# A change to a kernel

A Trainium2 kernel in Tile. Each change is traced through the code before it is run; then its result is given, and at the end why.

## The inputs

The reference program's inputs, by name, type and shape:

~~~text
x: float32 [2708, 128]
adj: float32 [2708, 2708]
L0_gnn_W: float32 [128, 128]
L0_gnn_b: float32 [128]
L1_gnn_Wq: float32 [1024, 128]
L1_gnn_Wk: float32 [1024, 128]
L1_gnn_Wv: float32 [1024, 128]
L1_gnn_Wo: float32 [128, 1024]
L2_gnn_W_n: float32 [128, 128]
L2_gnn_b_n: float32 [128]
L2_gnn_W_c: float32 [128, 128]
L2_gnn_b_c: float32 [128]
L2_gnn_gamma: float32 [128]
L2_gnn_beta: float32 [128]
L3_gnn_weight: float32 [128, 128]
L3_gnn_bias: float32 [128]
L3_gnn_w1: float32 [128, 256]
L3_gnn_b1: float32 [128]
~~~

## The kernel

This version passes the check below. Parts that the changes do not touch are left out, as marked.

~~~python
from contextlib import ExitStack
from itertools import chain
import concourse.bass as bass
import concourse.tile as tile
from concourse import mybir
from concourse.masks import make_identity
from concourse._compat import with_exitstack
FP = mybir.dt.float32
AF = mybir.ActivationFunctionType
ALU = mybir.AluOpType
AX = mybir.AxisListType
PSUM = bass.MemoryType.PSUM
DRAM = bass.MemoryType.DRAM
P = 128
BF = mybir.dt.bfloat16
BK = 512
HEAD = 8
GRP = 4
SLOT = 32
KS = 16
SEG = 5
CAND = 8 * SEG
ROOM = (16, 9, 8, 7, 7, 7, 6, 6, 6, 5, 5, 5, 5, 4, 4, 4, 4, 3, 3, 3, 2, 2)
STAY = 8
I32 = mybir.dt.int32
# ... lines 26 to 56 left out
):
    nc = tc.nc
    N, C = x.shape
    assert C == P
    HD = wq.shape[0]
    assert HD == C * HEAD
    KC = HD // P
    NG = C // GRP
    rows = _cuts(N, P)
    NT = len(rows)
    NF = N // P
    REM = N - NF * P
    cols = _cuts(N, BK)
    NC = len(cols)
# ... lines 71 to 73 left out
    const = ctx.enter_context(tc.tile_pool(name="const", bufs=1))
    keep = ctx.enter_context(tc.tile_pool(name="keep", bufs=1))
    dram = ctx.enter_context(tc.tile_pool(name="dram", bufs=1, space=DRAM))
    ident = const.tile([P, P], FP, name="ident")
    make_identity(nc, ident)
    ones = const.tile([P, P], FP, name="ones")
    nc.gpsimd.memset(ones, 1.0)
    eps = const.tile([P, 1], FP, name="eps")
    nc.gpsimd.memset(eps, EPS)
    x_sb = keep.tile([P, NT, C], FP, name="x_sb")
    deg = keep.tile([P, NT], FP, name="deg")
# ... lines 85 to 90 left out
    for t, (r0, _) in enumerate(rows):
# ... lines 92 to 100 left out
    ovf = keep.tile([1, 1], I32, name="ovf")
# ... lines 102 to 108 left out
    def neighbours(t, sz, a, pool, seg0, at48):
        cv = pool.tile([P, 2, CAND], FP, name="n_cv")
        ci = pool.tile([P, CAND], I32, name="n_ci")
        for i, (c0, w) in enumerate(segs):
            nc.vector.max(cv[:sz, 0, 8 * i : 8 * i + 8], a[:sz, c0 : c0 + w])
        yield
        for i, (c0, w) in enumerate(segs):
# ... lines 116 to 119 left out
        for i in range(0, KS, 8):
            v = nval[:sz, t, i : i + 8]
            src = cv[:sz, i // 8]
# ... lines 123 to 155 left out
    def load_rows(eng, dst, src):
        if NF:
            eng.dma_start(dst[:, :NF], src[: NF * P].rearrange("(t p) c -> p t c", p=P))
        if REM:
            eng.dma_start(dst[:REM, NF], src[NF * P :])
    def store_rows(eng, dst, src):
        if NF:
            eng.dma_start(dst[: NF * P].rearrange("(t p) c -> p t c", p=P), src[:, :NF])
        if REM:
            eng.dma_start(dst[NF * P :], src[:REM, NF])
    load_rows(nc.sync, x_sb, x)
    def row_of(pool, src, name):
        r = pool.tile([1, src.shape[0]], FP, name=name)
        nc.sync.dma_start(r, src.rearrange("(o c) -> o c", o=1))
        return r
# ... lines 171 to 174 left out
    def transposed(pool, work, ps, src, name):
        r, c = src.shape
        nr, ncc = r // P, c // P
        nat = work.tile([P, nr, c], FP, name=f"{name}_nat", tag="w_nat")
        nc.sync.dma_start(nat, src.rearrange("(t p) c -> p t c", p=P))
        dst = pool.tile([P, ncc, r], FP, name=name)
        for j in range(ncc):
            for i0, iw in _cuts(nr, 4):
                pt = ps.tile([P, BK], FP, name="w_ps", tag="tr")
                for i in range(iw):
                    nc.tensor.transpose(
                        pt[:, i * P : (i + 1) * P], nat[:, i0 + i, j * P : (j + 1) * P], ident
                    )
                nc.vector.tensor_copy(dst[:, j, i0 * P : (i0 + iw) * P], pt[:, : iw * P])
        return dst
    def norm_relu(pool, ps, name):
        h = pool.tile([P, NT, C], FP, name=f"h_{name}")
        hT = pool.tile([C, N], FP, name=f"hT_{name}")
        mv = pool.tile([P, NT, 2], FP, name=f"mv_{name}")
        nc.gpsimd.memset(mv, 1.0)
        for t, (_, sz) in enumerate(rows):
            st = pool.tile([P, nc.vector.BN_STATS_DIM], FP, name="ln_st", tag="ln_st", bufs=3)
            nc.vector.bn_stats(st[:sz], x_sb[:sz, t])
            nc.vector.bn_aggr(mv[:sz, t], st[:sz])
        rstd = pool.tile([P, NT], FP, name=f"rstd_{name}")
        nc.scalar.activation(rstd, mv[:, :, 1], AF.Sqrt, bias=eps)
        nc.vector.reciprocal(rstd, rstd)
        for t, (_, sz) in enumerate(rows):
            nc.vector.tensor_scalar(
                h[:sz, t], x_sb[:sz, t], mv[:sz, t, 0:1], rstd[:sz, t : t + 1],
                ALU.subtract, ALU.mult,
            )
            nc.scalar.activation(h[:sz, t], h[:sz, t], AF.Relu)
        for t0, tw in _cuts(NT, 4):
            pt = ps.tile([P, BK], FP, name="ln_ps", tag="tr")
            s0 = rows[t0][0]
            w = rows[t0 + tw - 1][0] + rows[t0 + tw - 1][1] - s0
            for t in range(tw):
                sz = rows[t0 + t][1]
                nc.tensor.transpose(
                    pt[:, t * P : t * P + sz], h[:sz, t0 + t], ident[:sz, :sz]
                )
            nc.vector.tensor_copy(hT[:, s0 : s0 + w], pt[:, :w])
        return h, hT
    pre = ExitStack()
    bp = pre.enter_context(tc.tile_pool(name="l01", bufs=1))
    hT = bp.tile([C, N], FP, name="hT")
    with ExitStack() as ph:
        lp = ph.enter_context(tc.tile_pool(name="l0", bufs=1))
# ... lines 224 to 226 left out
        tp = ph.enter_context(tc.tile_pool(name="l0_adjT", bufs=STAY))
        ps = ph.enter_context(tc.tile_pool(name="l0_ps", bufs=3, space=PSUM))
        pm = ph.enter_context(tc.tile_pool(name="l0_pm", bufs=2, space=PSUM))
        pa = ph.enter_context(tc.tile_pool(name="l0_pa", bufs=1, space=PSUM))
        def weight_turned(src, name):
            nat = ap.tile([P, KC, C], FP, name=f"{name}_nat", tag="a_nat")
            nc.sync.dma_start(nat, src.rearrange("(t p) c -> p t c", p=P))
            dst = bp.tile([P, HD], FP, name=name)
# ... lines 235 to 243 left out
        def rows_of_adj(t):
            r0, sz = rows[t]
# ... lines 246 to 248 left out
        def turned(t, a, both):
            sz = rows[t][1]
            at = tp.tile([P, NT, P], FP, name="a_tr")
            for m0, mw in _cuts(NT, 4):
                pt = ps.tile([P, 4, P], FP, name="a_ps", tag="tr")
                whole = sum(rows[m0 + m][1] == P for m in range(mw))
                for m in range(mw):
                    c0, cw = rows[m0 + m]
# ... lines 257 to 268 left out
        mv = lp.tile([P, NT, 2], FP, name="mv_0")
        nc.gpsimd.memset(mv, 1.0)
        with tc.manual_schedule():
# ... lines 272 to 280 left out
            rstd = lp.tile([P, NT], FP, name="rstd_0")
# ... lines 282 to 284 left out
                pt = ps.tile([P, BK], FP, name="ln_ps", tag="tr")
# ... lines 286 to 334 left out
            for i, t in enumerate(order):
                r0, sz = rows[t]
# ... lines 337 to 348 left out
                if t in early:
                    found.append(neighbours(t, sz, a, np_, seg0, at48))
# ... lines 351 to 354 left out
                seen.append(t)
# ... lines 356 to 360 left out
            for t in stay:
                nc.vector.scalar_tensor_tensor(
                    x_sb[:, t], sums0[t // 4][:, t % 4], dinv[:, t : t + 1], x_sb[:, t],
                    ALU.mult, ALU.add,
# ... lines 365 to 367 left out
            def normed_rows(t0, tw):
                hg = hp.tile([P, 4, C], FP, name="h_1", bufs=2)
                for t in range(t0, t0 + tw):
                    sz = rows[t][1]
                    st = hp.tile([P, nc.vector.BN_STATS_DIM], FP, name="ln_st")
                    nc.vector.bn_stats(st[:sz], x_sb[:sz, t])
                    nc.vector.bn_aggr(mv[:sz, t], st[:sz])
                yield
                r = rs1[:, t0 : t0 + tw]
                nc.scalar.activation(r, mv[:, t0 : t0 + tw, 1], AF.Sqrt, bias=eps)
                yield
                nc.vector.reciprocal(r, r)
                for t in range(t0, t0 + tw):
                    sz = rows[t][1]
                    nc.vector.tensor_scalar(
                        hg[:sz, t - t0], x_sb[:sz, t], mv[:sz, t, 0:1], rs1[:sz, t : t + 1],
                        ALU.subtract, ALU.mult,
                    )
                for t in range(t0, t0 + tw):
                    sz = rows[t][1]
                    nc.scalar.activation(hg[:sz, t - t0], hg[:sz, t - t0], AF.Relu)
                yield
                pt = ps.tile([P, BK], FP, name="ln_ps", tag="tr")
                s0 = rows[t0][0]
                w = rows[t0 + tw - 1][0] + rows[t0 + tw - 1][1] - s0
                for t in range(t0, t0 + tw):
                    sz = rows[t][1]
                    o = (t - t0) * P
                    nc.tensor.transpose(pt[:, o : o + sz], hg[:sz, t - t0], ident[:sz, :sz])
                nc.scalar.copy(hT[:, s0 : s0 + w], pt[:, :w])
                yield
            def norm(n):
                for _ in range(n):
                    while normed and next(normed[0], "done") == "done":
                        normed.pop(0)
            groups = _cuts(NT, 4)
            while groups and sum(groups[0]) <= STAY:
                normed.append(normed_rows(*groups.pop(0)))
            def product(t):
                sz = rows[t][1]
                at = there.pop(t)
                po = pm.tile([P, C], FP, name="l0_o", tag="mm")
                for m, (_, mz) in enumerate(rows):
# ... lines 411 to 414 left out
            def added(t, po):
                sz = rows[t][1]
                nc.vector.scalar_tensor_tensor(
                    x_sb[:sz, t], po[:sz], dinv[:sz, t : t + 1], x_sb[:sz, t],
                    ALU.mult, ALU.add,
                )
                if groups and sum(groups[0]) == t + 1:
                    normed.append(normed_rows(*groups.pop(0)))
            def positive(t):
                at = there.pop(t)
                for i, a in enumerate((at[:, :NF], at[:REM, NF:])):
                    n = a.shape[0]
                    nc.scalar.activation(
                        junk[:n, : a.shape[1] * P].rearrange("p (t c) -> p t c", c=P),
                        a, AF.Relu, scale=-1.0, accum_out=below[:n, 2 * t + i : 2 * t + i + 1],
# ... lines 430 to 432 left out
            for t in range(STAY, NT):
                if t + 3 < NT:
                    nat.append(rows_of_adj(t + 3))
                a = nat[t - STAY]
                sz = rows[t][1]
                if t not in early:
                    found.append(neighbours(t, sz, a, np_, seg0, at48))
                    look(2)
                there[t] = turned(t, a, False)
                if t - STAY + 1 < STAY:
                    positive(t - STAY + 1)
                nc.scalar.activation(
                    junk[:sz], a[:sz], AF.Relu, scale=-1.0,
                    accum_out=below[:sz, 2 * t : 2 * t + 1],
                )
                if t > STAY:
                    pos[t - 1] = product(t - 1)
                if t - 2 in pos:
                    added(t - 2, pos.pop(t - 2))
                look(3)
                norm(2)
            pos[NT - 1] = product(NT - 1)
            added(NT - 2, pos.pop(NT - 2))
            while found:
                look(1)
# ... lines 458 to 463 stand in the diff
    qkv_d = dram.tile([N * (P - 1) + NT * P, QKV], FP, name="qkv_d")
    o_d = dram.tile([N * P, HEAD], FP, name="o_d")
    q_n = dram.tile([NT * P, C, HEAD], FP, name="q_n")
    kv_n = dram.tile([NT * P, C, 2 * HEAD], FP, name="kv_n")
    more_n = dram.tile([NT * P, C, VW], FP, name="more_n")
    o_g = dram.tile([NG, P, GRP * NT * VW], FP, name="o_g")
    WHOLE = N // NT
    LEFT = N - WHOLE * NT
    assert WHOLE < P and 0 < LEFT < NT
    def load_group(eng, dst, g):
        for i in range(GRP):
            r0 = (g * GRP + i) * N
            eng.dma_start(
                dst[:, i].rearrange("p t k -> p (t k)"),
                qkv_d[r0 : r0 + P * NT].rearrange("(p t) k -> p (t k)", t=NT),
            )
    def store_group(eng, g, src):
        flat = o_d[g * GRP * N : (g + 1) * GRP * N].rearrange("(i n) k -> i n k", n=N)
        even = WHOLE // 16 * 16
        for p0, p1, nt in ((0, even, NT), (even, WHOLE, NT), (WHOLE, WHOLE + 1, LEFT)):
            eng.dma_start(
                flat[:, p0 * NT : p0 * NT + (p1 - p0) * nt].rearrange(
                    "i (p t) k -> p i (t k)", t=nt
                ),
                src[p0:p1, :, :nt].rearrange("p i t k -> p i (t k)"),
            )
    def store_nodes(eng, dst, src):
        eng.dma_start(dst.rearrange("(p t) k -> p t k", t=NT), src)
    top = keep.tile([P, 4], FP, name="top")
    most2 = keep.tile([P, 2, C], FP, name="most2")
    x1_d = dram.tile([N, C], FP, name="x1_d")
    store_rows(nc.sync, x1_d, x_sb)
    def in_order(pool, ps):
        B = KS + 1
        cnt = pool.tile([P, NT], FP, name="s_cnt")
        on = pool.tile([P, NT, KS], FP, name="s_on")
        nc.vector.tensor_scalar(on, nval, 0.0, None, ALU.is_gt)
        nc.vector.reduce_sum(cnt, on, axis=AX.X)
        ki = pool.tile([P, B, NT], I32, name="s_ki")
        nc.gpsimd.iota(ki, pattern=[[-1, B], [0, NT]], base=KS, channel_multiplier=0)
        ui = pool.tile([P, P], I32, name="s_ui")
        nc.gpsimd.iota(ui, pattern=[[1, P]], base=0, channel_multiplier=-1)
# ... lines 506 to 508 left out
        nc.vector.tensor_scalar(up, up, 0.0, None, ALU.is_gt)
        is_in = pool.tile([P, B, NT], FP, name="s_in")
        nc.vector.tensor_copy(is_in, ki)
        nc.vector.tensor_tensor(
            is_in, is_in, cnt[:, None].to_broadcast([P, B, NT]), ALU.is_equal
# ... lines 514 to 517 left out
        pt = ps.tile([P, BK], FP, name="s_tot", tag="tr")
        nc.tensor.matmul(pt[:, :W], ones, flat_in, start=True, stop=True)
# ... lines 520 to 522 left out
        pt = ps.tile([P, BK], FP, name="s_pre", tag="tr")
# ... lines 524 to 529 left out
        while w < W:
            nc.vector.tensor_copy(b[:, :w], a[:, :w])
            nc.vector.tensor_tensor(b[:, w:], a[:, w:], a[:, : W - w], ALU.add)
# ... lines 533 to 535 left out
        nc.vector.tensor_tensor(a, a, pre, ALU.add)
        nc.vector.tensor_tensor(a, a, flat_in, ALU.mult)
        place = pool.tile([P, NT], FP, name="s_place")
        nc.vector.reduce_sum(
            place, a.rearrange("p (b t) -> p t b", t=NT), axis=AX.X
        )
        at = pool.tile([P, NT], I32, name="s_at")
        nc.vector.tensor_copy(at, place)
        yield
        for t, (_, sz) in enumerate(rows):
            nc.gpsimd.indirect_dma_start(
                out=list_d,
                out_offset=bass.IndirectOffsetOnAxis(ap=at[:sz, t : t + 1], axis=0),
                in_=rec[:sz, t],
                in_offset=None,
# ... lines 551 to 553 left out
    with ExitStack() as ph:
        lp = ph.enter_context(tc.tile_pool(name="l1p", bufs=1))
        so = ph.enter_context(tc.tile_pool(name="l1p_so", bufs=1))
        op = ph.enter_context(tc.tile_pool(name="l1o", bufs=1))
        ps = ph.enter_context(tc.tile_pool(name="l1p_ps", bufs=2, space=PSUM))
        pm = ph.enter_context(tc.tile_pool(name="l1p_pm", bufs=6, space=PSUM))
# ... lines 560 to 563 left out
        with tc.manual_schedule():
# ... lines 565 to 567 left out
            sort = in_order(so, ps)
            n = 0
            for t, (r0, sz) in enumerate(rows):
                ot = ots[t % 3]
                for i in range(3):
                    scale = (C**-0.5, 1.0, 1.0)[i]
# ... lines 574 to 612 left out
    def project_out(both, turn_bank, sum_bank, woT, t):
        r0, sz = rows[t]
# ... lines 615 to 619 left out
        pt = turn_bank()
# ... lines 621 to 642 left out
    with ExitStack() as ph:
        lp = ph.enter_context(tc.tile_pool(name="l1_c", bufs=1))
# ... lines 645 to 647 left out
        sm = ph.enter_context(tc.tile_pool(name="l1_sm", bufs=2))
# ... lines 649 to 656 left out
        cw = lp.tile([P, NT, KS], FP, name="c_w")
# ... lines 658 to 735 left out
        def prepare(g, got):
# ... lines 737 to 751 left out
            part = sm.tile([P, GRP, VW], FP, name="v_part")
# ... lines 753 to 808 left out
        def sorted_rows():
# ... lines 810 to 814 left out
            for t, room in enumerate(ROOM):
                c0 = min(room, KS - 1)
# ... lines 817 to 823 left out
        S = 1
        def from_neighbours():
# ... lines 826 to 829 left out
            todo = [(t, s0, w) for t in range(NT) for s0, w in _cuts(ROOM[t], S)]
            qs, kvs, cs, accs, dens = {}, {}, {}, {}, {}
            c_two = ps_c.tile([P, 2, S, C], FP, name="c_c")
            done = []
            def load(b):
                t, s0, w = todo[b]
                r0, sz = rows[t]
                if s0 == 0:
                    qs[t] = tm.tile([P, C, HEAD], FP, name="c_q", tag="c_q")
                    nc.gpsimd.indirect_dma_start(
                        out=qs[t][:sz].rearrange("p c k -> p (c k)"),
                        out_offset=None,
                        in_=q_n.rearrange("n c k -> n (c k)"),
                        in_offset=bass.IndirectOffsetOnAxis(ap=s_row[:sz, t], axis=0),
                    )
                kvs[b] = big.tile([P, S, C, 2, HEAD], FP, name="c_kv", tag="big")
                for e in range(w):
                    nc.gpsimd.indirect_dma_start(
                        out=kvs[b][:sz, e].rearrange("p c e k -> p (c e k)"),
                        out_offset=None,
                        in_=kv_n.rearrange("n c k -> n (c k)"),
                        in_offset=bass.IndirectOffsetOnAxis(
# ... lines 852 to 904 left out
            def store():
                while done:
# ... lines 907 to 914 left out
                    nc.gpsimd.indirect_dma_start(
                        out=more_n.rearrange("n c k -> n (c k)"),
                        out_offset=bass.IndirectOffsetOnAxis(ap=s_row[:sz, t], axis=0),
                        in_=acc[:sz].rearrange("p c k -> p (c k)"),
                        in_offset=None,
# ... lines 920 to 954 left out
        def normalise(g, ring):
            last = g == NG - 1
# ... lines 957 to 997 left out
        done = 0
        late = []
        for t, (r0, sz) in enumerate(rows):
# ... lines 1001 to 1024 left out
        def begin(summed):
# ... lines 1026 to 1028 left out
            last = norm and i == NG - 1
# ... lines 1030 to 1042 left out
        def step(n, summed):
# ... lines 1044 to 1048 left out
            wait = next(entry[0], None)
# ... lines 1050 to 1062 left out
        parts = [(0, mid), (mid, NT)]
# ... lines 1064 to 1094 left out
        def with_values(d, h):
            t0, t1 = parts[h]
# ... lines 1097 to 1135 left out
        def turn(d, c):
            h, t0, n = chunks[c]
# ... lines 1138 to 1142 left out
        def evaluate(d, c):
            h, t0, n = chunks[c]
# ... lines 1145 to 1164 left out
            nc.vector.reduce_sum(
                ros[g][:, t0 : t0 + n, i],
                z[:, :n],
                axis=AX.X,
            )
        def bounds():
# ... lines 1171 to 1180 left out
            nc.vector.tensor_reduce(top[:, 2:3], nval, axis=AX.XY, op=ALU.max)
            nc.vector.tensor_reduce(top[:, 3:4], nval, axis=AX.XY, op=ALU.min)
# ... lines 1183 to 1185 left out
            nc.vector.tensor_reduce(low, below, axis=AX.X, op=ALU.max)
            nc.vector.tensor_tensor(top[:, 3:4], top[:, 3:4], low, ALU.max)
            nc.vector.tensor_tensor(top[:, 3:4], top[:, 3:4], full, ALU.max)
            nc.vector.tensor_reduce(low, eighth, axis=AX.X, op=ALU.max)
            nc.vector.tensor_tensor(top[:, 3:4], top[:, 3:4], low, ALU.max)
            yield
            pt = ps_t.tile([P, BK], FP, name="g_tr", tag="tr")
            nc.tensor.transpose(pt[:4, :P], top, ident)
            t4 = sm.tile([4, 1], FP, name="top4")
            nc.vector.tensor_reduce(t4, pt[:4, :P], axis=AX.X, op=ALU.max)
            yield
            pt = ps_t.tile([P, BK], FP, name="g_tr", tag="tr")
            nc.tensor.transpose(pt[:1, :4], t4, ident[:4, :4])
# ... lines 1199 to 1204 left out
            nc.vector.tensor_scalar(bnd[:, 2:3], bnd[:, 2:3], float(MAX_ADJ), None, ALU.is_le)
            nc.vector.tensor_tensor(bnd[:, 4:5], bnd[:, 4:5], bnd[:, 2:3], ALU.mult)
            nc.vector.tensor_scalar(bnd[:, 1:2], bnd[:, 1:2], MOST**2, None, ALU.is_le)
            nc.vector.tensor_tensor(bnd[:, 4:5], bnd[:, 4:5], bnd[:, 1:2], ALU.mult)
            nc.vector.tensor_scalar(bnd[:, 5:6], bnd[:, 3:4], 0.0, None, ALU.is_le)
            nc.vector.tensor_scalar(ovf, bnd[:, 5:6], -1.0, 1.0, ALU.mult, ALU.add)
            yield
            pt = ps_t.tile([P, BK], FP, name="g_tr", tag="tr")
            nc.tensor.matmul(pt[:, :1], ones[0:1], bnd[:, 5:6], start=True, stop=True)
            nc.vector.tensor_copy(few, pt[:, :1])
            nc.vector.tensor_tensor(bnd[:, 4:5], bnd[:, 4:5], bnd[:, 5:6], ALU.mult)
            nc.vector.tensor_scalar(flag[:, 0:1], bnd[:, 4:5], -1.0, 1.0, ALU.mult, ALU.add)
            nc.vector.tensor_scalar(
                flag[:, 1:2], bnd[:, 4:5], -float(C), float(C), ALU.mult, ALU.add
            )
        limits = bounds()
        with tc.manual_schedule():
# ... lines 1222 to 1240 left out
            for d in range(D):
                asked = queries(d + 1) if d + 1 < D else iter(())
                for c in range(NCH):
                    if d + 2 < D and c == 0:
                        while len(got) <= (d + 2) // GRP:
                            run(soon.pop(0))
# ... lines 1247 to 1249 left out
                    if d + 2 < D:
                        for _ in range(5 if c < 2 else NCH * 3):
                            next(keyed, None)
# ... lines 1253 to 1255 left out
                    for _ in range(3 if c < 4 else NCH * 3):
                        next(asked, None)
# ... lines 1258 to 1264 left out
                        with_values(d + 2, int(c > 2))
                    if soon and next(soon[0], "done") == "done":
                        soon.pop(0)
                    n += 1
                    owed += PACE
                    while owed >= 1 and first is not None:
                        owed -= 1
                        if next(first, "done") == "done":
                            first = None
                    if first is None:
                        owed = 0
                        for _ in range(3):
                            step(n, max((d - 1) // GRP, 0))
                    if d >= D - 3:
                        next(limits, None)
                g = d // GRP
                if d % GRP == GRP - 1 and g < NG - 1:
                    sums(g, ros.pop(g))
                if (d + 2) % GRP == 0 and (d + 2) // GRP + 1 < NG:
                    soon.append(prepare((d + 2) // GRP + 1, got))
            for _ in limits:
                pass
            for e in under_way:
                e[1] = min(e[1], n)
# ... lines 1289 to 1294 stand in the diff
        ap = ph.enter_context(tc.tile_pool(name="l2_adj", bufs=4))
        natural = []
        def rows_of_adj2(t):
            r0, sz = rows[t]
            a = ap.tile([P, N], FP, name="a2")
            nc.sync.dma_start(a[:sz], adj[r0 : r0 + sz])
            natural.append(a)
# ... lines 1302 to 1323 stand in the diff
            gp = gh.enter_context(tc.tile_pool(name="l1g", bufs=1))
            gw = gh.enter_context(tc.tile_pool(name="l1g_w", bufs=2))
            g_l = gh.enter_context(tc.tile_pool(name="l1g_l", bufs=1, space=PSUM))
            g_t = gh.enter_context(tc.tile_pool(name="l1g_t", bufs=1, space=PSUM))
            g_o = gh.enter_context(tc.tile_pool(name="l1g_o", bufs=1, space=PSUM))
            once = nc.values_load(flag[:, 0:1], min_val=0, max_val=1)
            heads = nc.values_load(flag[:, 1:2], min_val=0, max_val=C)
            with tc.For_i(0, heads) as d:
                nat = []
                for at in (q_at, k_at, slice(2 * HEAD, QKV)):
                    a = gp.tile([P, NT, at.stop - at.start], FP, name=f"g_nat{len(nat)}")
                    load_rows(nc.sync, a, qkv_d[bass.ds(d * N, N), at])
                    nat.append(a)
                q, k, v = nat
                kT = gp.tile([HEAD, N], FP, name="g_kT")
                for t, (r0, sz) in enumerate(rows):
                    pt = g_t.tile([P, BK], FP, name="g_tr", tag="tr")
                    nc.tensor.transpose(pt[:HEAD, :sz], k[:sz, t], ident[:sz, :sz])
                    nc.vector.tensor_copy(kT[:, r0 : r0 + sz], pt[:HEAD, :sz])
                o = gp.tile([P, NT, HEAD], FP, name="g_o")
                for t, (r0, sz) in enumerate(rows):
                    an = gw.tile([P, N], FP, name="g_adj")
                    nc.sync.dma_start(an[:sz], adj[r0 : r0 + sz])
                    pt = g_t.tile([P, BK], FP, name="g_tr", tag="tr")
                    nc.tensor.transpose(pt[:HEAD, :sz], q[:sz, t], ident[:sz, :sz])
                    qT = gw.tile([HEAD, P], FP, name="g_qT")
                    nc.vector.tensor_copy(qT[:, :sz], pt[:HEAD, :sz])
                    pl = g_l.tile([P, NC, BK], FP, name="g_l")
                    for c, (c0, cw) in enumerate(cols):
                        nc.tensor.matmul(
                            pl[:sz, c, :cw], qT[:, :sz], kT[:, c0 : c0 + cw], start=True, stop=True
                        )
                        nc.vector.scalar_tensor_tensor(
                            an[:sz, c0 : c0 + cw],
                            pl[:sz, c, :cw],
                            0.5,
                            an[:sz, c0 : c0 + cw],
                            ALU.mult,
                            ALU.add,
                        )
                    mx = gw.tile([P, 1], FP, name="g_mx")
                    nc.vector.tensor_reduce(mx[:sz], an[:sz], axis=AX.X, op=ALU.max)
                    nc.vector.tensor_scalar_mul(mx[:sz], mx[:sz], -2.0)
                    nc.scalar.activation(an[:sz], an[:sz], AF.Exp, bias=mx[:sz], scale=2.0)
                    po = g_o.tile([P, VW], FP, name="g_acc")
                    for m, (m0, mz) in enumerate(rows):
                        pt = g_t.tile([P, BK], FP, name="g_tr", tag="tr")
                        nc.tensor.transpose(
                            pt[:mz, :sz], an[:sz, m0 : m0 + mz], ident[:sz, :sz]
# ... lines 1373 to 1379 left out
                    nc.vector.reciprocal(rs[:sz], po[:sz, HEAD:])
                    nc.vector.tensor_scalar_mul(o[:sz, t], po[:sz, :HEAD], rs[:sz])
                store_rows(nc.sync, o_d[bass.ds(d * N, N)], o)
            with tc.For_i(0, once):
                load_rows(nc.sync, x_sb, x1_d)
                woT = load_wo(gp, gp, g_t, "wo")
                for t in range(NT):
# ... lines 1387 to 1390 left out
                    for _ in project_out(
                        both,
                        lambda: g_l.tile([P, NC, BK], FP, name="g_l"),
# ... lines 1394 to 1398 left out
        ps = ph.enter_context(tc.tile_pool(name="l2_ps", bufs=2, space=PSUM))
        h, hT = norm_relu(lp, ps, "2")
        ag = lp.tile([C, N], FP, name="ag")
        with tc.tile_pool(name="l2_pa", bufs=1, space=PSUM) as pa:
            pg = pa.tile([C, NC, BK], FP, name="pg")
            for t, (r0, sz) in enumerate(rows):
                if t >= len(natural):
                    rows_of_adj2(t)
                a = natural[t]
                for c, (c0, cw) in enumerate(cols):
                    nc.tensor.matmul(
                        pg[:, c, :cw], h[:sz, t], a[:sz, c0 : c0 + cw],
                        start=t == 0, stop=t == NT - 1,
                    )
            for c, (c0, cw) in enumerate(cols):
                nc.vector.tensor_tensor(
                    ag[:, c0 : c0 + cw], pg[:, c, :cw], diB[:, c0 : c0 + cw], ALU.mult
                )
        y = lp.tile([C, N], FP, name="y2")
        st = lp.tile([C, NC, nc.vector.BN_STATS_DIM], FP, name="bn_st")
        for c, (c0, cw) in enumerate(cols):
            py = ps.tile([P, BK], FP, name="y_ps", tag="tr")
            nc.tensor.matmul(
                py[:, :cw], wnT[:, 0], ag[:, c0 : c0 + cw], start=True, stop=False
            )
            nc.tensor.matmul(
                py[:, :cw], wcT[:, 0], hT[:, c0 : c0 + cw], start=False, stop=True
            )
            nc.scalar.activation(y[:, c0 : c0 + cw], py[:, :cw], AF.Identity, bias=bias)
            nc.vector.bn_stats(st[:, c], y[:, c0 : c0 + cw])
        mv = lp.tile([C, 2], FP, name="bn_mv")
        nc.vector.bn_aggr(mv, st.rearrange("p c k -> p (c k)"))
# ... lines 1431 to 1481 stand in the diff
                nc.gpsimd.indirect_dma_start(
                    out=g[:sz, i],
                    out_offset=None,
                    in_=gate_d,
                    in_offset=bass.IndirectOffsetOnAxis(ap=idx[:sz, i : i + 1], axis=0),
                )
            z = pool.tile([P, KS, C], FP, name="z")[:, :k]
            nc.vector.tensor_tensor(
                z[:sz], g[:sz, :, :C], own[:sz, None].to_broadcast([sz, k, C]), ALU.add
            )
            nc.scalar.activation(z[:sz], z[:sz], AF.Sigmoid)
            c = pool.tile([P, KS], FP, name="c")[:, :k]
            nc.vector.reduce_sum(c[:sz], z[:sz], axis=AX.X)
            nc.vector.tensor_tensor(c[:sz], c[:sz], val[:sz], ALU.mult)
            nc.vector.tensor_tensor(
                z[:sz], g[:sz, :, C:], c[:sz, :, None].to_broadcast([sz, k, C]), ALU.mult
            )
            return z
        nc.vector.tensor_scalar_mul(s_val, s_val, few)
        with tc.tile_pool(name="l3_more", bufs=2) as mp, tc.tile_pool(
            name="l3_once", bufs=1
        ) as m1, tc.tile_pool(name="l3_mps", bufs=1, space=PSUM) as ps:
# ... lines 1504 to 1513 stand in the diff
                for t, (r0, sz) in enumerate(rows):
                    key = mp.tile([P, N], FP, name="key")
# ... lines 1516 to 1576 stand in the diff
                    mT = mp.tile([C, P], FP, name="more_T")
                    nc.vector.tensor_copy(mT[:, :sz], pt[:, :sz])
# ... lines 1579 to 1586 stand in the diff
            t, ot = ready.pop(0)
            sz = rows[t][1]
            nc.gpsimd.indirect_dma_start(
                out=out,
                out_offset=bass.IndirectOffsetOnAxis(ap=s_row[:sz, t], axis=0),
                in_=ot[:sz],
                in_offset=None,
            )
        sm = ph.enter_context(tc.tile_pool(name="l3_sm", bufs=2))
        ps = ph.enter_context(tc.tile_pool(name="l3_ps", bufs=3, space=PSUM))
        pm = ph.enter_context(tc.tile_pool(name="l3_pm", bufs=3, space=PSUM))
        for t, (_, sz) in enumerate(rows):
            row = bass.IndirectOffsetOnAxis(ap=s_row[:sz, t], axis=0)
            own = gp.tile([P, 2 * C], FP, name="own")
            nc.gpsimd.indirect_dma_start(
                out=own[:sz], out_offset=None, in_=own_d, in_offset=row
            )
            k = ROOM[t]
            z = gated(gp, own[:, :C], sz, s_nbr[:, t], s_val[:, t, :k], k)
            pu = ps.tile([C, P], FP, name="sup_ps")
            for i in range(k):
                nc.tensor.matmul(
                    pu[:, :sz], z[:sz, i], ident[:sz, :sz], start=i == 0, stop=i == k - 1
                )
            su = sm.tile([C, P], FP, name="sup")
            nc.scalar.copy(su[:, :sz], pu[:, :sz])
            po = pm.tile([P, C], FP, name="l3_o")
            nc.tensor.matmul(po[:sz], su[:, :sz], w3_sb, start=True, stop=False)
            nc.tensor.matmul(po[:sz], ones[0:1, :sz], b3_sb, start=False, stop=True)
            ot = gp.tile([P, C], FP, name="o3")
            nc.vector.tensor_tensor(ot[:sz], own[:sz, C:], po[:sz], ALU.add)
            ready.append((t, ot))
# ... lines 1619 to 1622 left out
_INS = [
    "x", "adj", "L0_gnn_W", "L0_gnn_b", "L1_gnn_Wq", "L1_gnn_Wk", "L1_gnn_Wv", "L1_gnn_Wo",
# ... lines 1625 to 1627 left out
def kernel(**inputs):
# ... lines 1629 to 1635 left out
    for name in _INS:
        a = _np.ascontiguousarray(inputs[name])
        arrays[f"in_{name}_dram"] = a
        args.append(
# ... lines 1640 to 1643 left out
    args.append(
# ... lines 1645 to 1650 left out
~~~

## The check

Each version is built for the chip and then run in the instruction-level simulator with its race detector on. The run must end, and the outputs must be finite and agree with the reference within bounds. A version can fail by a data race, a semaphore race, a deadlock, NaN or inf, wrong values, a read of memory that it has not written, or a refusal by the build. The simulator fills memory that was never written with NaN and refuses most reads of bytes that still belong to an earlier tile. Tile gives a tile its slot at its first write; tiles of one tag take their slots in the order in which the code first writes them, while other ready work may be reordered; a deadlock over slots is found when the kernel is built.

## Change 1, to the kernel above

~~~diff
--- before.py
+++ after.py
@@ -458,6 +458,12 @@
             added(NT - 1, pos.pop(NT - 1))
             while normed:
                 norm(1)
+    di_d = dram.tile([N, 1], FP, name="di_d")
+    di = keep.tile([P, NT, 1], FP, name="di")
+    nc.vector.tensor_scalar(di[:, :, 0], deg, 0.0, None, ALU.is_equal)
+    nc.vector.tensor_tensor(di[:, :, 0], di[:, :, 0], deg, ALU.add)
+    nc.vector.reciprocal(di[:, :, 0], di[:, :, 0])
+    store_rows(nc.sync, di_d, di)
     VW = HEAD + 1
     QKV = 3 * HEAD + 1
     q_at, k_at, v_at = (slice(i * HEAD, (i + 1) * HEAD) for i in range(3))
@@ -1289,6 +1295,12 @@
             while beside or under_way:
                 if not step(n, NG):
                     n += 1
+    gate_d = dram.tile([N + 1, 2 * C], FP, name="gate_d")
+    own_d = dram.tile([N, 2 * C], FP, name="own_d")
+    l3 = ctx.enter_context(tc.tile_pool(name="l3", bufs=1))
+    w3_sb = l3.tile([C, C], FP, name="w3_sb")
+    b3_sb = l3.tile([1, C], FP, name="b3_sb")
+    b1B = l3.tile([P, C], FP, name="b1B")
     with ExitStack() as ph:
         lp = ph.enter_context(tc.tile_pool(name="l2", bufs=1))
         wk_pool = ph.enter_context(tc.tile_pool(name="l2w", bufs=2))
@@ -1302,22 +1314,19 @@
         with tc.tile_pool(name="l2_ps0", bufs=2, space=PSUM) as ps:
             wnT = transposed(lp, wk_pool, ps, wn2, "wnT")
             wcT = transposed(lp, wk_pool, ps, wc2, "wcT")
+            w1T = transposed(l3, wk_pool, ps, w1, "w1T")
+            nc.sync.dma_start(w3_sb, w3)
+            nc.sync.dma_start(b3_sb, b3.rearrange("(o c) -> o c", o=1))
+            nc.sync.dma_start(b1B, b1.partition_broadcast(P))
             bias = column_of(lp, bn2, "bn2_sb")
             bc_sb = column_of(lp, bc2, "bc2_sb")
             g_sb = column_of(lp, gamma, "g_sb")
             be_sb = column_of(lp, beta, "be_sb")
             nc.vector.tensor_tensor(bias, bias, bc_sb, ALU.add)
-            di = lp.tile([P, NT], FP, name="di")
-            nc.vector.tensor_scalar(di, deg, 0.0, None, ALU.is_equal)
-            nc.vector.tensor_tensor(di, di, deg, ALU.add)
-            nc.vector.reciprocal(di, di)
             diB = lp.tile([P, N], FP, name="diB")
-            for t, (r0, sz) in enumerate(rows):
-                dg = lp.tile([P, P], FP, name="dg", tag="dg", bufs=2)
-                nc.vector.tensor_scalar_mul(dg[:sz, :sz], ident[:sz, :sz], di[:sz, t : t + 1])
-                pd = ps.tile([P, BK], FP, name="d_ps", tag="tr")
-                nc.tensor.matmul(pd[:, :sz], ones[:sz], dg[:sz, :sz], start=True, stop=True)
-                nc.scalar.copy(diB[:, r0 : r0 + sz], pd[:, :sz])
+            nc.sync.dma_start(
+                diB, di_d.rearrange("n o -> (o n)").partition_broadcast(P)
+            )
         for t in range(min(4, NT)):
             rows_of_adj2(t)
         with ExitStack() as gh:
@@ -1431,51 +1440,100 @@
         rstd = lp.tile([C, 1], FP, name="bn_rstd")
         nc.scalar.activation(rstd, mv[:, 1:2], AF.Sqrt, bias=eps)
         nc.vector.reciprocal(rstd, rstd)
-        for c, (c0, cw) in enumerate(cols):
-            yc = y[:, c0 : c0 + cw]
-            nc.vector.tensor_scalar(yc, yc, mv[:, 0:1], rstd, ALU.subtract, ALU.mult)
-            nc.scalar.activation(yc, yc, AF.Relu, bias=be_sb, scale=g_sb)
-            for t, (r0, sz) in enumerate(rows):
-                if c0 <= r0 < c0 + cw:
-                    pt = ps.tile([P, BK], FP, name="y_tr", tag="tr")
-                    nc.tensor.transpose(pt[:sz, :C], y[:, r0 : r0 + sz], ident)
-                    nc.vector.tensor_tensor(x_sb[:sz, t], x_sb[:sz, t], pt[:sz, :C], ALU.add)
-    gate_d = dram.tile([N + 1, 2 * C], FP, name="gate_d")
-    own_d = dram.tile([N, 2 * C], FP, name="own_d")
+        shift = lp.tile([C, 1], FP, name="shift")
+        nc.vector.tensor_tensor(rstd, rstd, g_sb, ALU.mult)
+        nc.vector.tensor_tensor(shift, mv[:, 0:1], rstd, ALU.mult)
+        nc.vector.tensor_tensor(shift, be_sb, shift, ALU.subtract)
+        with tc.tile_pool(name="l3_g4", bufs=3) as g4, tc.tile_pool(
+            name="l3_ln", bufs=2, space=PSUM
+        ) as p_ln, tc.tile_pool(name="l3_ab", bufs=2, space=PSUM) as p_ab, tc.manual_schedule():
+            z1 = g4.tile([1, 2 * C], FP, name="tab_z", bufs=1)
+            nc.vector.memset(z1, 0.0)
+            nc.sync.dma_start(gate_d[N : N + 1], z1)
+            def column(c):
+                c0, cw = cols[c]
+                t0 = c0 // P
+                part = [(t - t0, rows[t][1]) for t in range(t0, min(t0 + BK // P, NT))]
+                whole = sum(sz == P for _, sz in part)
+                parts = [(0, whole, P)] if whole else []
+                parts += [(i, i + 1, sz) for i, sz in part if sz < P]
+                yc = y[:, c0 : c0 + cw]
+                nc.scalar.activation(yc, yc, AF.Relu, bias=shift, scale=rstd)
+                yield
+                pt = ps.tile([P, 4, C], FP, name="y_tr", tag="tr")
+                for i, sz in part:
+                    nc.tensor.transpose(
+                        pt[:sz, i], yc[:, i * P : i * P + sz], ident
+                    )
+                xg = x_sb[:, t0 : t0 + len(part)]
+                own = g4.tile([P, 4, 2, C], FP, name="own4")
+                tab = g4.tile([P, 4, 2, C], FP, name="tab4")
+                for a, b, sz in parts:
+                    nc.vector.tensor_tensor(xg[:sz, a:b], xg[:sz, a:b], pt[:sz, a:b], ALU.add)
+                st3 = g4.tile([P, 4, nc.vector.BN_STATS_DIM], FP, name="st3")
+                mv3 = g4.tile([P, 4, 2], FP, name="mv3")
+                nc.gpsimd.memset(mv3, 1.0)
+                for i, sz in part:
+                    nc.vector.bn_stats(st3[:sz, i], xg[:sz, i])
+                    nc.vector.bn_aggr(mv3[:sz, i], st3[:sz, i])
+                for a, b, sz in parts:
+                    nc.gpsimd.tensor_copy(own[:sz, a:b, 1], xg[:sz, a:b])
+                yield
+                rs3 = g4.tile([P, 4], FP, name="rs3")
+                nc.scalar.activation(rs3, mv3[:, :, 1], AF.Sqrt, bias=eps)
+                yield
+                nc.vector.reciprocal(rs3, rs3)
+                for i, sz in part:
+                    nc.vector.tensor_scalar(
+                        tab[:sz, i, 1], xg[:sz, i], mv3[:sz, i, 0:1], rs3[:sz, i : i + 1],
+                        ALU.subtract, ALU.mult,
+                    )
+                yield
+                for a, b, sz in parts:
+                    nc.scalar.activation(tab[:sz, a:b, 1], tab[:sz, a:b, 1], AF.Relu)
+                yield
+                pt = p_ln.tile([P, BK], FP, name="ln_ps", tag="tr")
+                for i, sz in part:
+                    nc.tensor.transpose(
+                        pt[:, i * P : i * P + sz], tab[:sz, i, 1], ident[:sz, :sz]
+                    )
+                hT3 = g4.tile([C, BK], FP, name="hT3")
+                nc.scalar.copy(hT3[:, :cw], pt[:, :cw])
+                yield
+                pw = p_ab.tile([P, 4, 2, C], FP, name="ab_ps")
+                for i, sz in part:
+                    nc.tensor.matmul(
+                        pw[:sz, i].rearrange("p a c -> p (a c)"),
+                        hT3[:, i * P : i * P + sz],
+                        w1T.rearrange("p a c -> p (a c)"),
+                        start=True,
+                        stop=True,
+                    )
+                yield
+                for a, b, sz in parts:
+                    nc.scalar.copy(tab[:sz, a:b, 0], pw[:sz, a:b, 0])
+                    nc.vector.tensor_tensor(
+                        own[:sz, a:b, 0],
+                        pw[:sz, a:b, 1],
+                        b1B[:sz, None].to_broadcast([sz, b - a, C]),
+                        ALU.add,
+                    )
+                for a, b, sz in parts:
+                    n0 = c0 + a * P
+                    for dst, src in ((gate_d, tab), (own_d, own)):
+                        nc.sync.dma_start(
+                            dst[n0 : n0 + (b - a - 1) * P + sz].rearrange(
+                                "(t p) k -> p t k", p=sz
+                            ),
+                            src[:sz, a:b].rearrange("p t a c -> p t (a c)"),
+                        )
+                yield
+            going, todo = [], list(range(NC))
+            while going or todo:
+                if todo:
+                    going.append(column(todo.pop(0)))
+                going = [g for g in going if next(g, "done") != "done"]
     with ExitStack() as ph:
-        lp = ph.enter_context(tc.tile_pool(name="l3", bufs=1))
-        w3_sb = lp.tile([C, C], FP, name="w3_sb")
-        nc.sync.dma_start(w3_sb, w3)
-        b3_sb = row_of(lp, b3, "b3_sb")
-        b1_sb = row_of(lp, b1, "b1_sb")
-        bn = lp.tile([P, NT, C], FP, name="bn")
-        more = lp.tile([P, NT, C], FP, name="more")
-        nc.gpsimd.memset(more, 0.0)
-        with tc.tile_pool(name="l3w", bufs=1) as wk_pool, tc.tile_pool(
-            name="l3_pw", bufs=4, space=PSUM
-        ) as ps, tc.tile_pool(name="l3_tab", bufs=4) as tp:
-            w1T = transposed(lp, wk_pool, ps, w1, "w1T")
-            h, hT = norm_relu(lp, ps, "3")
-            for t, (r0, sz) in enumerate(rows):
-                pw = ps.tile([P, BK], FP, name="ab_ps", tag="tr")
-                nc.tensor.matmul(
-                    pw[:sz, : 2 * C],
-                    hT[:, r0 : r0 + sz],
-                    w1T.rearrange("p a c -> p (a c)"),
-                    start=True,
-                    stop=False,
-                )
-                nc.tensor.matmul(
-                    pw[:sz, C : 2 * C], ones[0:1, :sz], b1_sb, start=False, stop=True
-                )
-                g = tp.tile([P, 2, C], FP, name="tab")
-                nc.scalar.copy(g[:sz, 0], pw[:sz, :C])
-                nc.scalar.copy(g[:sz, 1], h[:sz, t])
-                nc.vector.tensor_copy(bn[:sz, t], pw[:sz, C : 2 * C])
-                nc.sync.dma_start(gate_d[r0 : r0 + sz], g[:sz].rearrange("p a c -> p (a c)"))
-            z = tp.tile([1, 2 * C], FP, name="tab_z")
-            nc.vector.memset(z, 0.0)
-            nc.sync.dma_start(gate_d[N : N + 1], z)
         def gated(pool, own, sz, idx, val, k):
             g = pool.tile([P, KS, 2 * C], FP, name="g")[:, :k]
             for i in range(k):
@@ -1504,10 +1562,14 @@
             revj = m1.tile([P, N], FP, name="revj")
             last = m1.tile([P, NT], FP, name="last")
             count = m1.tile([P, NT], FP, name="count")
-            nc.vector.memset(last, float(N + 1))
-            nc.vector.memset(count, 0.0)
             adj_flat = adj.rearrange("n m -> (n m)").rearrange("(e o) -> e o", o=1)
+            more = m1.tile([P, NT, C], FP, name="more")
+            bn = m1.tile([P, NT, 2 * C], FP, name="bn")
             with tc.For_i(0, nc.values_load(ovf, min_val=0, max_val=1)):
+                nc.vector.memset(last, float(N + 1))
+                nc.vector.memset(count, 0.0)
+                nc.gpsimd.memset(more, 0.0)
+                load_rows(nc.sync, bn, own_d)
                 ri = mp.tile([P, N], I32, name="key")
                 nc.gpsimd.iota(ri, pattern=[[-1, N]], base=N, channel_multiplier=0)
                 nc.vector.tensor_copy(revj, ri)
@@ -1516,61 +1578,60 @@
                     nc.sync.dma_start(key[:sz], adj[r0 : r0 + sz])
                     nc.vector.tensor_scalar(key[:sz], key[:sz], 0.0, None, ALU.not_equal)
                     nc.vector.reduce_sum(count[:sz, t : t + 1], key[:sz], axis=AX.X)
-            most = mp.tile([P, 1], FP, name="most")
-            nc.vector.tensor_reduce(most, count, axis=AX.X, op=ALU.max)
-            pt = ps.tile([P, BK], FP, name="most_ps", tag="most_ps")
-            nc.tensor.transpose(pt[:1, :P], most, ident)
-            n_f = mp.tile([1, 1], FP, name="n_f")
-            nc.vector.tensor_reduce(n_f, pt[:1, :P], axis=AX.X, op=ALU.max)
-            nc.vector.tensor_scalar_add(n_f, n_f, 7.0)
-            n_i = mp.tile([1, 1], I32, name="n_i")
-            nc.vector.tensor_copy(n_i, n_f)
-            nc.vector.tensor_scalar(n_i, n_i, 3, None, ALU.logical_shift_right)
-            rounds = nc.values_load(n_i, min_val=0, max_val=N // 8 + 1)
-            with tc.For_i(0, rounds):
-                for t, (r0, sz) in enumerate(rows):
-                    key = mp.tile([P, N], FP, name="key")
-                    nc.sync.dma_start(key[:sz], adj[r0 : r0 + sz])
-                    nc.vector.scalar_tensor_tensor(
-                        key[:sz], key[:sz], 0.0, revj[:sz], ALU.not_equal, ALU.mult
-                    )
-                    nc.vector.scalar_tensor_tensor(
-                        key[:sz], key[:sz], last[:sz, t : t + 1], key[:sz], ALU.is_lt, ALU.mult
-                    )
-                    m = mp.tile([P, 8], FP, name="key_m")
-                    nc.vector.max(m[:sz], key[:sz])
-                    nc.vector.tensor_copy(last[:sz, t : t + 1], m[:sz, 7:8])
-                    f = mp.tile([P, 8], FP, name="col_f")
-                    idx = mp.tile([P, 8], I32, name="idx")
-                    ent = mp.tile([P, 8], I32, name="ent")
-                    val = mp.tile([P, 8], FP, name="val")
-                    nc.vector.tensor_scalar(f[:sz], m[:sz], -1.0, float(N), ALU.mult, ALU.add)
-                    nc.vector.tensor_copy(idx[:sz], f[:sz])
-                    row = mp.tile([P, 1], I32, name="row_i")
-                    nc.gpsimd.iota(row, pattern=[[0, 1]], base=r0, channel_multiplier=1)
-                    base = mp.tile([P, 1], FP, name="row_f")
-                    nc.vector.tensor_copy(base, row)
-                    nc.vector.tensor_scalar_mul(base, base, float(N))
-                    nc.vector.tensor_scalar(
-                        f[:sz], f[:sz], base[:sz], float(N * N - 1), ALU.add, ALU.min
-                    )
-                    nc.vector.tensor_copy(ent[:sz], f[:sz])
-                    for i in range(8):
-                        nc.gpsimd.indirect_dma_start(
-                            out=val[:sz, i : i + 1],
-                            out_offset=None,
-                            in_=adj_flat,
-                            in_offset=bass.IndirectOffsetOnAxis(ap=ent[:sz, i : i + 1], axis=0),
+                most = mp.tile([P, 1], FP, name="most")
+                nc.vector.tensor_reduce(most, count, axis=AX.X, op=ALU.max)
+                pt = ps.tile([P, BK], FP, name="most_ps", tag="most_ps")
+                nc.tensor.transpose(pt[:1, :P], most, ident)
+                n_f = mp.tile([1, 1], FP, name="n_f")
+                nc.vector.tensor_reduce(n_f, pt[:1, :P], axis=AX.X, op=ALU.max)
+                nc.vector.tensor_scalar_add(n_f, n_f, 7.0)
+                n_i = mp.tile([1, 1], I32, name="n_i")
+                nc.vector.tensor_copy(n_i, n_f)
+                nc.vector.tensor_scalar(n_i, n_i, 3, None, ALU.logical_shift_right)
+                rounds = nc.values_load(n_i, min_val=0, max_val=N // 8 + 1)
+                with tc.For_i(0, rounds):
+                    for t, (r0, sz) in enumerate(rows):
+                        key = mp.tile([P, N], FP, name="key")
+                        nc.sync.dma_start(key[:sz], adj[r0 : r0 + sz])
+                        nc.vector.scalar_tensor_tensor(
+                            key[:sz], key[:sz], 0.0, revj[:sz], ALU.not_equal, ALU.mult
                         )
-                    nc.vector.tensor_scalar(m[:sz], m[:sz], 0.0, None, ALU.is_gt)
-                    nc.vector.tensor_tensor(val[:sz], val[:sz], m[:sz], ALU.mult)
-                    z = gated(mp, bn[:, t], sz, idx, val, 8)
-                    e = mp.tile([P, C], FP, name="extra")
-                    nc.vector.reduce_sum(
-                        e[:sz], z[:sz].rearrange("p k c -> p c k"), axis=AX.X
-                    )
-                    nc.vector.tensor_tensor(more[:sz, t], more[:sz, t], e[:sz], ALU.add)
-            with tc.For_i(0, nc.values_load(ovf, min_val=0, max_val=1)):
+                        nc.vector.scalar_tensor_tensor(
+                            key[:sz], key[:sz], last[:sz, t : t + 1], key[:sz], ALU.is_lt, ALU.mult
+                        )
+                        m = mp.tile([P, 8], FP, name="key_m")
+                        nc.vector.max(m[:sz], key[:sz])
+                        nc.vector.tensor_copy(last[:sz, t : t + 1], m[:sz, 7:8])
+                        f = mp.tile([P, 8], FP, name="col_f")
+                        idx = mp.tile([P, 8], I32, name="idx")
+                        ent = mp.tile([P, 8], I32, name="ent")
+                        val = mp.tile([P, 8], FP, name="val")
+                        nc.vector.tensor_scalar(f[:sz], m[:sz], -1.0, float(N), ALU.mult, ALU.add)
+                        nc.vector.tensor_copy(idx[:sz], f[:sz])
+                        row = mp.tile([P, 1], I32, name="row_i")
+                        nc.gpsimd.iota(row, pattern=[[0, 1]], base=r0, channel_multiplier=1)
+                        base = mp.tile([P, 1], FP, name="row_f")
+                        nc.vector.tensor_copy(base, row)
+                        nc.vector.tensor_scalar_mul(base, base, float(N))
+                        nc.vector.tensor_scalar(
+                            f[:sz], f[:sz], base[:sz], float(N * N - 1), ALU.add, ALU.min
+                        )
+                        nc.vector.tensor_copy(ent[:sz], f[:sz])
+                        for i in range(8):
+                            nc.gpsimd.indirect_dma_start(
+                                out=val[:sz, i : i + 1],
+                                out_offset=None,
+                                in_=adj_flat,
+                                in_offset=bass.IndirectOffsetOnAxis(ap=ent[:sz, i : i + 1], axis=0),
+                            )
+                        nc.vector.tensor_scalar(m[:sz], m[:sz], 0.0, None, ALU.is_gt)
+                        nc.vector.tensor_tensor(val[:sz], val[:sz], m[:sz], ALU.mult)
+                        z = gated(mp, bn[:, t, :C], sz, idx, val, 8)
+                        e = mp.tile([P, C], FP, name="extra")
+                        nc.vector.reduce_sum(
+                            e[:sz], z[:sz].rearrange("p k c -> p c k"), axis=AX.X
+                        )
+                        nc.vector.tensor_tensor(more[:sz, t], more[:sz, t], e[:sz], ALU.add)
                 for t, (r0, sz) in enumerate(rows):
                     pt = ps.tile([P, BK], FP, name="more_ps", tag="most_ps")
                     nc.tensor.transpose(pt[:, :sz], more[:sz, t], ident[:sz, :sz])
@@ -1579,8 +1640,7 @@
                     pt = ps.tile([P, BK], FP, name="more_ps", tag="most_ps")
                     nc.tensor.matmul(pt[:sz, :C], mT[:, :sz], w3_sb, start=True, stop=True)
                     nc.vector.tensor_tensor(x_sb[:sz, t], x_sb[:sz, t], pt[:sz, :C], ALU.add)
-        store_rows(nc.sync, own_d[:, :C], bn)
-        store_rows(nc.sync, own_d[:, C:], x_sb)
+                store_rows(nc.sync, own_d[:, C:], x_sb)
         gp = ph.enter_context(tc.tile_pool(name="l3_g", bufs=4))
         ready = []
         def scatter():
~~~

### Trace

**Step 1. The hunks.**
- Hunk 1: `di_d` in DRAM, `di` [P, NT, 1] in `keep`. The reciprocal degree moves here and is stored.
- Hunk 2: `gate_d`, `own_d` and pool `l3` open earlier, with `w3_sb`, `b3_sb`, `b1B`.
- Hunk 3: `w1T` is turned beside `wnT`; `diB` comes from a broadcast DMA instead of diagonal matmuls.
- Hunk 4: the batch norm is folded into one activation. The generator `column` runs under `tc.manual_schedule()`, with pools `l3_g4` (bufs=3), `l3_ln` and `l3_ab` (PSUM, bufs=2 each).
- Hunk 5: `last`, `count`, `more`, `bn` are initialised inside the `ovf` loop.
- Hunks 6 and 7: the rounds loop moves into the `ovf` loop; `own_d[:, C:]` is stored again at its end.

**Step 2. Sizes.** `ROOM` has 22 entries, and `for t, room in enumerate(ROOM)` pairs with `rows`, so NT = 22. With `WHOLE < P` and `0 < LEFT`, N lies in 2689 to 2815. Hence NC = 6, NF = 21, and the last column holds tile 20 (whole) and tile 21 (partial).

**Step 3. Hunk 1.** Are all rows of `di_d` written before `diB` reads them? `store_rows` sends `src[:, :NF]` to the first NF·128 rows and `src[:REM, NF]` to the rest. The view `"n o -> (o n)"` is N values, broadcast to P partitions, which is the shape of `diB`. The value is 1/(deg + (deg == 0)), as before. Tile orders the read after the writes. This closes.

**Step 4. Hunks 2 and 3.** `transposed(l3, wk_pool, ps, w1, "w1T")` gives [P, 2, C], the form the old code fed to the matmul. `b1B` is added in place of the old ones-row matmul with `b1_sb`. Its rows `b1B[:sz, None]` are all filled by the broadcast. `w3_sb` and `b3_sb` are loaded before the later `ph` block reads them. Nothing is missing here.

**Step 5. The folded norm.** Previously (y − mean)·rstd, then relu(g·that + be). Now `rstd` becomes rstd·g and `shift` = be − mean·rstd·g; relu(y·rstd + shift) is the same value. In `yc` the activation works in place per column. Values agree.

**Step 6. PSUM room and legality.** `l2_ps` holds tag "tr", two banks. `l3_ln` holds two. `pw` is [P, 4, 2, C], 4·2·128·4 = 4096 bytes, two banks, times two bufs is four. The total is 8, exactly the 8 banks of the Trainium skill's PSUM page. `pg` left with its `with` block. Each matmul writes 256 fp32 columns, 1 KiB, so i = 0, 1 lie in the first bank and 2, 3 in the second; none crosses. All are start and stop at once, so a cleared bit costs nothing. The Pool instruction `nc.gpsimd.tensor_copy(own[...], xg[...])` reads SBUF only. Each `tensor_tensor` has one PSUM input. Legal.

**Step 7. Unwritten bytes in `column`.** For the last column `mv3` slots 2 and 3 are 1.0 from the memset, so the square root over [P, 4] reads written bytes. `hT3[:, :cw]` copies exactly the cw transposed columns. The stores read `[:sz, a:b]` with both halves of `tab` and `own` written. The destination has (b−a−1)·P + sz rows, which is (b−a)·sz both for whole tiles and for a single partial one. Closed.

**Step 8. How long do the tiles of `l3_g4` live?** The driver is

`if todo: going.append(column(todo.pop(0)))` and `going = [g for g in going if next(g, "done") != "done"]`.

Each round adds one column and advances every column by one stage, older first. Stages: 1 relu of `yc`; 2 transpose, add, stats, `own` copy; 3 sqrt; 4 `tensor_scalar` into `tab`; 5 relu; 6 transpose and `hT3`; 7 matmul into `pw`; 8 copies out and stores. Counting rounds from 0, column c runs stage s in round c + s − 1.

- `mv3`: rounds c+1 to c+3. Column c+3 first writes in round c+4. Three slots suffice.
- `hT3`: rounds c+5 to c+6. `pw`: c+6 to c+7, two slots, next user c+8. Both suffice.
- `own`: first written in round c+1, last read by the store in round c+7. Column c+3 first writes in round c+4.

So `own4` needs six live tiles (columns 0 to 5 between rounds 6 and 7) and has three slots.

**Step 9. Does that merely wait, or lock?** Column 3, round 4, on GpSimd: `nc.gpsimd.memset(mv3, 1.0)` goes through (column 0's `mv3` was last read in round 3). Then `nc.gpsimd.tensor_copy(own[:sz, a:b, 1], xg[:sz, a:b])` is the first write of the fourth `own4` and needs column 0's slot. That slot is free only after column 0's stage 8: Vector's `tensor_tensor` into `own[:sz, a:b, 0]` and the `own_d` store, round 7.

Vector, round 5, column 4, stage 2: `nc.vector.bn_aggr(mv3[:sz, i], st3[:sz, i])` must follow the GpSimd memset of column 4's `mv3`. In code order that memset stands behind column 3's blocked `own` copy. ScalarE, VectorE and GpSimd take their queues in FIFO order by the Trainium skill's PSUM page. So Vector stops in round 5, and column 0's add into `own`, in round 7 on that same queue, is never reached. The cycle is: own(3) copy → own(0) add → bn_aggr(4) → memset(4) → own(3) copy.

**Step 10. Can reordering open it?** If the memset of column 4 were emitted before column 3's `own` copy, column 0 could finish, since it needs nothing from later columns. The block is under `tc.manual_schedule()`, and the staged generators only make sense if code order is kept per engine. The implementation of `manual_schedule` is not printed, so this is the remaining doubt. With code order kept, the cycle holds on every run.

**Step 11. `tab4`.** It lives rounds c+3 to c+7; column 3 first writes in round 6, before column 0's store in round 7. Vector waits for a store fed by ScalarE's copy and PE's matmul of round 6, neither behind Vector's blocked entry, so on the queues this alone would resolve. It still shows bufs=3 is short for the pipeline.

**Step 12. Hunks 5 and 6.** `last`, `count`, `more` and `bn` are all written inside the loop before their readers. `bn` is loaded from `own_d`, written in hunk 4; only `:REM` rows of its last tile are filled and `gated` reads `[:sz]`. When `ovf` is 0 nothing reads them. `own[..., 1]` already carries x, and with `ovf` set the loop rewrites that half. No fault.

**Step 13. Weighing.** Values, PSUM room and initialisation hold. The one fault is the slot cycle on `own4`: six columns in flight over three slots in manually ordered code, which would be met when the kernel is built, before any simulation. The forecast is a deadlock, with the doubt of step 10 as the way it could pass.

Verdict before the run: it deadlocks (chance of passing: 24 in 100).

### Result

The version deadlocked.

~~~text
DeadlockException: Deadlock detected!
Tile own4_30599 (needed by I-30613, InstTensorCopy from kernel.py::1480) is waiting for a slot of tag 'own4' (without tag= or offset=, a tile's tag is its name) of pool 'l3_g4' (bufs=3); all of that tag's slots are held by own4_30519, own4_30542, own4_30570.
If the tiles on a line above must be live at the same time, raise bufs= for their tag or give some of them another tag.
  line 1707, in kernel: with _tile.TileContext(nc) as tc:
~~~

## Trying a fix

Steps 8 and 9 found this fault: `own4_30599`, wanted by the `InstTensorCopy` I-30613, is column 3's tile, and `own4_30519`, `own4_30542` and `own4_30570` of columns 0 to 2 hold all three slots of `l3_g4`. Six are needed; `tab4` of step 11 needs four.

~~~diff
--- before.py
+++ after.py
@@ -1467,6 +1467,6 @@
                     )
                 xg = x_sb[:, t0 : t0 + len(part)]
-                own = g4.tile([P, 4, 2, C], FP, name="own4")
-                tab = g4.tile([P, 4, 2, C], FP, name="tab4")
+                own = g4.tile([P, 4, 2, C], FP, name="own4", bufs=6)
+                tab = g4.tile([P, 4, 2, C], FP, name="tab4", bufs=4)
                 for a, b, sz in parts:
                     nc.vector.tensor_tensor(xg[:sz, a:b], xg[:sz, a:b], pt[:sz, a:b], ALU.add)
~~~

With NC = 6, six `own4` slots mean that no column waits for another. Column c+4 first writes `tab4` in round c+7, after column c's store in the code, so four slots suffice. The four extra tiles of 4096 bytes add 16 KiB per partition, likely less than the closed `l1g` pools used. The left-out allocations and a fault hidden behind this build error remain as risks; a pass is more likely. Chance of passing: 82 in 100.

The patched version passed the check.

The run confirms that the two larger counts together end the deadlock and that the memory suffices; the patched version was not run on a chip. It cures the fault without adding order. "Six are needed" holds for no waiting: by the queues five would do, as no column follows column 5. "`tab4` needs four" is too strong too: step 11 lets three resolve. No run tested either half alone. The cost is 16 KiB per partition.

## Why change 1 failed

The message shows the wait: with all slots held, a first write waits. A cycle forms if the release stands behind that wait, directly or, as here, through a chain over several engines. In the old table loop each `tab` was filled and its store issued before the next tile's turn came in the code, so no release stood behind a later tile's first write. The staggered columns put it there. That `tc.manual_schedule()` keeps code order is inferred from the outcome.

On a chip. The build stops while the instructions are being ordered, so no program exists and nothing reaches a chip.

The trace in hindsight. Step 8 decided it, with `own` held from round c+1 to c+7 over three slots; step 9 closed the cycle. One claim in step 10 does not hold: moving column 4's memset ahead of column 3's `own` copy would not let column 0 finish. Column 5's memset would still stand behind that copy on GpSimd, and column 5's `bn_aggr`, in round 6, stands on Vector ahead of column 0's add in round 7. The result settles step 10's doubt whether reordering could free the slot: it did not. The message names the slot, its waiter and its holders, not the memset and `bn_aggr` links. Step 11's shortage of `tab4` never came up alone (not run); the patched version has four slots for that tag.

To carry over. When a loop is turned into staggered generators under a manual schedule, count for each tag the rounds from a tile's first write to its last read, and compare the tiles live at once with `bufs`. Where they exceed it, follow whether the releasing instruction stands behind the waiting one, on the same engine or through a chain of waits across engines.
